# A change to a kernel

A Trainium2 kernel in Tile for eight cores. Each change is traced through the code before it is run; then its result is given, and at the end why.

## The inputs

From the reference program:

~~~python
kernel_name = 'mk_xattn_ffn_d1_seqx_r2_5c1a54'
~~~

The reference program's inputs, by name, type and shape, before any split over the cores:

~~~text
x: bfloat16 [2, 1024, 2048]
ctx_4096: bfloat16 [2, 2048, 2048]
L0_xattn_x1_scale: bfloat16 [1]
L0_xattn_x1_zp: bfloat16 [1]
L0_xattn_x2_scale: bfloat16 [1]
L0_xattn_x2_zp: bfloat16 [1]
L0_ffn_w_gate: bfloat16 [1024, 2048]
L0_ffn_s_wgate: bfloat16 [1024]
L0_ffn_w_up: bfloat16 [1024, 2048]
L0_ffn_s_wup: bfloat16 [1024]
L0_ffn_w_down: bfloat16 [2048, 1024]
L0_ffn_s_wdown: bfloat16 [2048]
L0_ffn_inv_gate: bfloat16 [2048]
L0_ffn_inv_up: bfloat16 [2048]
L0_ffn_inv_inter: bfloat16 [1024]
~~~

## The kernel

This version passes the check below.

~~~python
import concourse.bass as bass
import concourse.tile as tile
from concourse import mybir
from concourse.libnrt import (
    PhysicalAddress,
    get_dma_mask_from_physical,
    logical_to_physical_core_id,
)
from concourse.masks import make_identity
F32 = mybir.dt.float32
F16 = mybir.dt.float16
BF16 = mybir.dt.bfloat16
I16 = mybir.dt.int16
ALU = mybir.AluOpType
ACTF = mybir.ActivationFunctionType
GROUPS = [list(range(8))]
EPS = 1e-5
NT = 10
LAG = 4
def input_shard_spec():
    eight = ("core_a", "core_b", "hbm")
    return {
        "x": ("core_a", ("core_b", "hbm"), None),
        "ctx_4096": ("core_a", None, None),
        "L0_ffn_w_gate": (eight, None),
        "L0_ffn_w_up": (eight, None),
        "L0_ffn_w_down": (eight, None),
    }
def kernel(tc, ins, outs):
    nc = tc.nc
    V, A, T, G = nc.vector, nc.scalar, nc.tensor, nc.gpsimd
    out = outs[0]
    x_d = ins["x"].rearrange("b s d -> (b s) d")
    ctx_d = ins["ctx_4096"].rearrange("b s d -> (b s) d")
    wg_d, wu_d, wd_d = ins["L0_ffn_w_gate"], ins["L0_ffn_w_up"], ins["L0_ffn_w_down"]
    out_v = out.rearrange("b s d -> (b s) d").rearrange("(r t p) c -> t p r c", r=8, t=2)
    P = tc.sbuf_pool(name="persist", bufs=1)
    TP = tc.psum_pool(name="tp", bufs=2)
    ACC = tc.psum_pool(name="acc", bufs=6)
    S4 = tc.sbuf_pool(name="s4", bufs=6)
    SM = tc.sbuf_pool(name="small", bufs=4)
    QT = tc.sbuf_pool(name="qt", bufs=4)
    WGU = tc.sbuf_pool(name="wgu", bufs=1)
    with tc.manual_schedule(), P as P, TP as TP, ACC as ACC, S4 as S4, SM as SM, QT as QT, WGU as WGU:
        x2 = [P.tile([128, 2048], F32, name=f"x2_{t}") for t in range(2)]
        x_t = [x2[t][:, 1024:2048].bitcast(BF16) for t in range(2)]
        raw = P.tile([128, 4], BF16, name="rawsc")
        for i, n in enumerate(("x1_scale", "x2_scale", "x1_zp", "x2_zp")):
            A.dma_start(out=raw[:, i:i + 1], in_=ins["L0_xattn_" + n][:].unsqueeze(0).to_broadcast([128, 1]))
        for h in range(2):
            nc.sync.dma_start(out=x_t[0][:, h * 1024:(h + 1) * 1024], in_=x_d[0:128, h * 1024:(h + 1) * 1024])
        nc.sync.dma_start(out=x_t[1], in_=x_d[128:256, :])
        rg = S4.tile([128, 2048], BF16, name="rg", tag="s4")
        nc.sync.dma_start(out=rg[:], in_=wg_d[:, :])
        bc = {}
        for n in ("inv_gate", "inv_up"):
            bc[n] = P.tile([128, 2048], BF16, name="bc_" + n)
            nc.sync.dma_start(out=bc[n][0:1, :], in_=ins["L0_ffn_" + n][:].unsqueeze(0))
        id16 = P.tile([128, 128], F16, name="id16")
        idb = P.tile([128, 128], BF16, name="idb")
        make_identity(nc, idb[:])
        make_identity(nc, id16[:])
        half = P.tile([128, 1], F32, name="half")
        G.memset(half[:], -0.5)
        ones = P.tile([128, 1], F16, name="ones")
        G.memset(ones[:], 1.0)
        for n in ("inv_gate", "inv_up"):
            G.partition_broadcast(bc[n][:], bc[n][0:1, :])
        sc4 = P.tile([128, 4], F32, name="sc4")
        rs = P.tile([128, 2], F32, name="rs")
        nz1 = P.tile([128, 1], F32, name="nz1")
        s12 = P.tile([128, 1], F32, name="s12")
        nsz = P.tile([128, 1], F32, name="nsz")
        V.tensor_copy(sc4[:], raw[:])
        V.reciprocal(rs[:], sc4[:, 0:2])
        V.tensor_scalar(nz1[:], sc4[:, 2:3], -1.0, None, ALU.mult)
        V.tensor_tensor(s12[:], sc4[:, 0:1], sc4[:, 1:2], ALU.mult)
        V.scalar_tensor_tensor(nsz[:], s12[:], -1.0, sc4[:, 3:4], ALU.mult, ALU.mult)
        rs1, rs2 = rs[:, 0:1], rs[:, 1:2]
        z1, z2 = sc4[:, 2:3], sc4[:, 3:4]
        sh_g = [P.tile([128, 8, 128], BF16, name=f"shg{p}") for p in range(2)]
        sh_u = [P.tile([128, 8, 128], BF16, name=f"shu{p}") for p in range(2)]
        sh_d = [P.tile([128, 4, 2, 128], BF16, name=f"shd{p}") for p in range(2)]
        ab = {n: P.tile([128, 2048], BF16, name="ab_" + n) for n in ("inv_gate", "inv_up")}
        def power(ve):
            r = SM.tile([128, 1], F32, name="rstd", tag="rstd")
            G.tensor_tensor(r[:], ve[:], half[:], ALU.pow)
            return r
        def stats_begin():
            return SM.tile([128, 4, 6], F32, name="st", tag="st")
        def stats_chunk(st, src, c):
            V.bn_stats(st[:, c, :], src[:, c * 512:(c + 1) * 512])
        def stats_end(st):
            mv = SM.tile([128, 2], F32, name="mv", tag="mv")
            V.bn_aggr(mv[:], st[:].rearrange("p a b -> p (a b)"))
            ve = SM.tile([128, 1], F32, name="ve", tag="ve")
            V.tensor_scalar(ve[:], mv[:, 1:2], EPS, None, ALU.add)
            return mv, power(ve)
        def transpose8(q, h, ident, dt):
            ps = TP.tile([128, 8, 128], dt, name="tps", tag="tps")
            for j in range(8):
                k = h * 8 + j
                T.transpose(ps[:, j, :], q[:, k * 128:(k + 1) * 128], ident[:])
            return ps
        def ln1_ab(mv, rstd):
            a = SM.tile([128, 1], F32, name="a", tag="a")
            b = SM.tile([128, 1], F32, name="b", tag="b")
            V.tensor_tensor(a[:], rstd[:], rs1, ALU.mult)
            V.scalar_tensor_tensor(b[:], mv[:, 0:1], -1.0, a[:], ALU.mult, ALU.mult)
            V.tensor_tensor(b[:], b[:], z1, ALU.add)
            return a, b
        x1T = [QT.tile([128, 16, 128], F16, name=f"x1T{t}", tag="qt") for t in range(2)]
        q1 = [S4.tile([128, 2048], F16, name=f"q1_{t}", tag="s4") for t in range(2)]
        def hs(h):
            return slice(h * 1024, (h + 1) * 1024)
        st = stats_begin()
        for c in range(4):
            stats_chunk(st, x_t[0], c)
        mv, rstd = stats_end(st)
        a0, b0 = ln1_ab(mv, rstd)
        for h in range(2):
            V.tensor_scalar(q1[0][:, hs(h)].bitcast(I16), x_t[0][:, hs(h)], a0[:, 0:1], b0[:, 0:1], ALU.mult, ALU.add)
            V.tensor_scalar(q1[0][:, hs(h)], q1[0][:, hs(h)].bitcast(I16), 0.0, 255.0, ALU.max, ALU.min)
        def shard(dst, src):
            for p in range(2):
                ps = transpose8(src, p, idb, BF16)
                A.copy(dst[p][:], ps[:])
        shard(sh_g, rg)
        ps = transpose8(q1[0], 0, id16, F16)
        V.tensor_scalar(x1T[0][:, 0:8, :], ps[:], z1, None, ALU.subtract)
        ps = transpose8(q1[0], 1, id16, F16)
        A.activation(x1T[0][:, 8:16, :], ps[:], ACTF.Identity, bias=nz1[:, 0:1])
        gW = [WGU.tile([128, 8, 8, 128], BF16, name=f"gw{p}") for p in range(2)]
        uW = [WGU.tile([128, 8, 8, 128], BF16, name=f"uw{p}") for p in range(2)]
        CP = tc.sbuf_pool(name="ctxp", bufs=1)
        with CP as CP:
            ctxA, ctxB = [None] * 16, [None] * 16
            def load(k, h):
                if h == 0:
                    ct = CP.tile([128, 1024], F16, name="ctxA", tag="ctxA", bufs=9)
                    ctxA[k] = ct
                else:
                    ct = CP.tile([128, 1024], F16, name=f"ctxB{k}")
                    ctxB[k] = ct
                nc.sync.dma_start(out=ct[:].bitcast(BF16), in_=ctx_d[k * 128:(k + 1) * 128, hs(h)])
            def quant(k, h, on_act):
                ct = (ctxA if h == 0 else ctxB)[k]
                r, i = ct[:].bitcast(BF16), ct[:].bitcast(I16)
                if on_act:
                    A.activation(i, r, ACTF.Identity, scale=rs2, bias=z2)
                else:
                    V.tensor_scalar(i, r, rs2, z2, ALU.mult, ALU.add)
                V.tensor_scalar(ct[:], i, 0.0, 255.0, ALU.max, ALU.min)
            acc0 = [ACC.tile([128, 512], F32, name="acc", tag="acc") for _ in range(4)]
            acc1 = [ACC.tile([128, 512], F32, name="acc", tag="acc") for _ in range(2)]
            def xmm(t, k, cs):
                acc = (acc0, acc1)[t]
                for c in cs:
                    src = ctxA[k] if c < 2 else ctxB[k]
                    T.matmul(acc[c][:], x1T[t][:, k, :], src[:, (c % 2) * 512:(c % 2 + 1) * 512],
                             start=k == 0, stop=k == 15)
            sm1 = SM.tile([128, 2], F32, name="sm1", tag="sm1")
            nm1 = SM.tile([128, 1], F32, name="nm1", tag="nm1")
            mv1 = SM.tile([128, 1], F32, name="mv1", tag="mv1")
            ve1 = SM.tile([128, 1], F32, name="ve", tag="ve")
            A.activation(q1[1][:], x_t[1], ACTF.Identity, accum_out=sm1[:, 0:1])
            for k in range(2):
                load(k, 0)
                load(k, 1)
            quant(0, 0, False)
            V.tensor_scalar(nm1[:], sm1[:, 0:1], -1.0 / 2048, None, ALU.mult)
            V.tensor_scalar(mv1[:], sm1[:, 0:1], 1.0 / 2048, None, ALU.mult)
            A.activation(q1[1][:], x_t[1], ACTF.Square, bias=nm1[:, 0:1], accum_out=sm1[:, 1:2])
            quant(0, 1, False)
            V.tensor_scalar(ve1[:], sm1[:, 1:2], 1.0 / 2048, EPS, ALU.mult, ALU.add)
            r1 = power(ve1)
            quant(1, 0, False)
            a1, b1 = ln1_ab(mv1, r1)
            A.activation(q1[1][:].bitcast(I16), x_t[1], ACTF.Identity, scale=a1[:, 0:1], bias=b1[:, 0:1])
            quant(1, 1, False)
            ru = S4.tile([128, 2048], BF16, name="ru", tag="s4")
            rd = [S4.tile([128, 1024], BF16, name=f"rd{i}", tag="s4") for i in range(2)]
            for k in range(NT):
                if k + 2 < NT:
                    load(k + 2, 0)
                    load(k + 2, 1)
                elif k + 2 == NT:
                    for kk in range(NT, 16):
                        load(kk, 0)
                if k >= 2:
                    if k > 2:
                        quant(k, 0, False)
                        quant(k, 1, True)
                    else:
                        quant(k, 0, False)
                        quant(k, 1, False)
                xmm(0, k, range(4))
                if k == 1:
                    V.tensor_scalar(q1[1][:], q1[1][:].bitcast(I16), 0.0, 255.0, ALU.max, ALU.min)
                    for h in range(2):
                        ps = transpose8(q1[1], h, id16, F16)
                        if h == 0:
                            V.tensor_scalar(x1T[1][:, 0:8, :], ps[:], z1, None, ALU.subtract)
                        else:
                            A.activation(x1T[1][:, 8:16, :], ps[:], ACTF.Identity, bias=nz1[:, 0:1])
                if k >= LAG:
                    xmm(1, k - LAG, range(2))
                if k == NT - 3:
                    for n in ("inv_gate", "inv_up"):
                        V.tensor_scalar(ab[n][:].bitcast(I16), bc[n][:].bitcast(I16), 0x7FFF, None, ALU.bitwise_and)
            for k in range(NT, 16):
                load(k, 1)
                quant(k, 0, k % 2 == 1)
                xmm(0, k, (0, 1))
                if (k - NT) % 2:
                    xmm(1, NT - LAG + (k - NT) // 2, range(2))
            nc.sync.dma_start(out=ru[:], in_=wu_d[:, :])
            for i in range(2):
                nc.sync.dma_start(out=rd[i][:], in_=wd_d[i * 128:(i + 1) * 128, :])
            def evac_x2(t, c, acc):
                sl = slice(c * 512, (c + 1) * 512)
                V.scalar_tensor_tensor(x2[t][:, sl], acc[:], s12[:, 0:1], x_t[t][:, sl], ALU.mult, ALU.add)
            st0 = stats_begin()
            mark = SM.tile([1, 2], F16, name="mark", tag="mark")
            for k in range(NT, 16):
                if k == 14:
                    G.tensor_copy(mark[:], ctxB[k][0:1, 0:2])
                quant(k, 1, k % 3 != 1)
                if k in (11, 12):
                    evac_x2(0, k - 11, acc0[k - 11])
                if k in (13, 14):
                    stats_chunk(st0, x2[0], k - 13)
                xmm(0, k, (2, 3))
                if (k - NT) % 2:
                    xmm(1, NT - LAG + 3 + (k - NT) // 2, range(2))
            COL = tc.collective(replica_groups=GROUPS, alternate_barrier_sems=True, shared_outs=[w[:] for w in gW + uW], sems=4)
            with COL as cc:
                incs = []
                def bcast(p, dst, src):
                    incs.append(cc.remote_dma_broadcast_einops(
                        dst[:].rearrange("p r k i -> p r (k i)"), src[:].rearrange("p k i -> p (k i)"),
                        remote_sem=cc.sems[p], repeat="R p c -> S p R c"))
                for p in range(2):
                    bcast(p, gW[p], sh_g[p])
                k0 = NT - LAG + 6
                for k in range(k0, 16):
                    xmm(1, k, range(2))
                shard(sh_u, ru)
                for p in range(2):
                    bcast(2 + p, uW[p], sh_u[p])
                for c in (2, 3):
                    evac_x2(0, c, acc0[c])
                    stats_chunk(st0, x2[0], c)
                    acc1.append(ACC.tile([128, 512], F32, name="acc", tag="acc"))
                for c in (2, 3):
                    for k in range(16):
                        xmm(1, k, (c,))
                for p in range(4):
                    cc.wait_inc(cc.sems[p], incs[p], acquire=[(gW + uW)[p][:]])
            for p in range(2):
                ps = TP.tile([128, 4, 2, 128], BF16, name="tps", tag="tps")
                for j in range(4):
                    for i in range(2):
                        T.transpose(ps[:, j, i, :], rd[i][:, (p * 4 + j) * 128:(p * 4 + j + 1) * 128], idb[:])
                A.copy(sh_d[p][:], ps[:])
            beta = []
            for t in range(2):
                pr = TP.tile([128, 1], F32, name="pr", tag="tps")
                for k in range(16):
                    T.matmul(pr[:], x1T[t][:, k, :], ones[:], start=k == 0, stop=k == 15)
                bt = P.tile([128, 1], F32, name=f"beta{t}")
                A.activation(bt[:], pr[:], ACTF.Copy, scale=nsz[:, 0:1])
                beta.append(bt)
        WS = (("g", "inv_gate"), ("u", "inv_up"))
        def ln2_head(t, st):
            mv, rstd = stats_end(st)
            nb = SM.tile([128, 1], F32, name="nb", tag="b")
            V.scalar_tensor_tensor(nb[:], mv[:, 0:1], -1.0, rstd[:], ALU.mult, ALU.mult)
            xn = S4.tile([128, 2048], BF16, name="xn", tag="s4")
            an = S4.tile([128, 2048], BF16, name="an", tag="s4")
            A.activation(xn[:, hs(1)], x2[t][:, hs(1)], ACTF.Identity, scale=rstd[:, 0:1], bias=nb[:, 0:1])
            V.tensor_scalar(xn[:, hs(0)], x2[t][:, hs(0)], rstd[:, 0:1], nb[:, 0:1], ALU.mult, ALU.add)
            for h in range(2):
                V.tensor_scalar(an[:, hs(h)].bitcast(I16), xn[:, hs(h)].bitcast(I16), 0x7FFF, None, ALU.bitwise_and)
            return xn, an
        def ln2_scale(an, w, inv):
            q = S4.tile([128, 2048], F16, name="q2" + w, tag="s4")
            mx = SM.tile([128, 1], F32, name="mx", tag="mx")
            V.tensor_tensor_reduce(q[:].bitcast(BF16), an[:], ab[inv][:], 1.0, 0.0, ALU.mult, ALU.max, mx[:])
            sc = SM.tile([128, 1], F32, name="sc", tag="sc" + w)
            rq = SM.tile([128, 1], F32, name="rq", tag="rq")
            V.tensor_scalar(sc[:], mx[:], 1.0 / 127.0, 1e-8, ALU.mult, ALU.max)
            V.reciprocal(rq[:], sc[:])
            return q, sc, rq
        def ln2_q(xn, inv, q, rq):
            for h in range(2):
                xs = S4.tile([128, 1024], F32, name="xs", tag="s4")
                G.tensor_tensor(xs[:], xn[:, hs(h)], bc[inv][:, hs(h)], ALU.mult)
                A.activation(q[:, hs(h)].bitcast(I16), xs[:], ACTF.Copy, scale=rq[:, 0:1])
        def ln2_t(q, name):
            qt = QT.tile([128, 16, 128], F16, name=name, tag="qt")
            for h in range(2):
                V.tensor_copy(q[:, hs(h)], q[:, hs(h)].bitcast(I16))
                ps = transpose8(q, h, id16, F16)
                if h == 0:
                    V.tensor_copy(qt[:, 0:8, :], ps[:])
                else:
                    A.copy(qt[:, 8:16, :], ps[:])
            return qt
        DN = tc.sbuf_pool(name="dn", bufs=1)
        S2 = tc.sbuf_pool(name="s2p", bufs=4)
        with DN as DN, S2 as S2:
            dW = [DN.tile([128, 8, 1024], BF16, name=f"dn{p}") for p in range(2)]
            for n, w in (("s_wgate", 1024), ("s_wup", 1024), ("inv_inter", 1024), ("s_wdown", 2048)):
                bc[n] = DN.tile([128, w], BF16, name="bc_" + n)
            def bc_load():
                for n in ("s_wgate", "s_wup", "inv_inter", "s_wdown"):
                    nc.sync.dma_start(out=bc[n][0:1, :], in_=ins["L0_ffn_" + n][:].unsqueeze(0))
                for n in ("s_wgate", "s_wup", "inv_inter", "s_wdown"):
                    G.partition_broadcast(bc[n][:], bc[n][0:1, :])
            def mm_w(accs, qt, W, k, js):
                for j in js:
                    T.matmul(accs[j][:], qt[:, k, :], W[k // 8][:, 4 * j:4 * j + 4, k % 8, :],
                             start=k == 0, stop=k == 15)
            def new_acc(n):
                return [ACC.tile([128, 512], F32, name="acc", tag="acc") for _ in range(n)]
            def js_(j):
                return slice(j * 512, (j + 1) * 512)
            def inter_g(acc, sc):
                r = []
                for j in range(2):
                    g = S2.tile([128, 512], F32, name="g", tag="s2")
                    V.scalar_tensor_tensor(g[:], acc[j][:], sc[:, 0:1], bc["s_wgate"][:, js_(j)], ALU.mult, ALU.mult)
                    A.activation(g[:], g[:], ACTF.Silu)
                    r.append(g)
                return r
            def inter_u(acc, sc, gs):
                it = S4.tile([128, 1024], F32, name="it", tag="s4")
                mx = SM.tile([128, 2], F32, name="mx2", tag="mx2")
                for j in range(2):
                    u = S2.tile([128, 512], F32, name="u", tag="s2")
                    V.scalar_tensor_tensor(u[:], acc[j][:], sc[:, 0:1], bc["s_wup"][:, js_(j)], ALU.mult, ALU.mult)
                    V.tensor_tensor(u[:], gs[j][:], u[:], ALU.mult)
                    ib = S2.tile([128, 512], BF16, name="ib", tag="s1", bufs=1)
                    V.tensor_scalar(ib[:], u[:], 10.0, -10.0, ALU.min, ALU.max)
                    V.tensor_tensor(it[:, js_(j)], ib[:], bc["inv_inter"][:, js_(j)], ALU.mult)
                    V.tensor_reduce(mx[:, j:j + 1], it[:, js_(j)], mybir.AxisListType.X, ALU.max,
                                    apply_absolute_value=True)
                sc = SM.tile([128, 1], F32, name="sci", tag="sci")
                rq = SM.tile([128, 1], F32, name="rq", tag="rq")
                V.tensor_tensor(sc[:], mx[:, 0:1], mx[:, 1:2], ALU.max)
                V.tensor_scalar(sc[:], sc[:], 1.0 / 127.0, 1e-8, ALU.mult, ALU.max)
                V.reciprocal(rq[:], sc[:])
                q = S2.tile([128, 1024], F16, name="qi", tag="qi", bufs=1)
                for j in range(2):
                    A.activation(q[:, js_(j)].bitcast(I16), it[:, js_(j)], ACTF.Copy, scale=rq[:, 0:1])
                return q, sc
            def inter_t(q):
                qt = QT.tile([128, 8, 128], F16, name="qiT", tag="qt")
                for j in range(2):
                    V.tensor_copy(q[:, js_(j)], q[:, js_(j)].bitcast(I16))
                ps = transpose8(q, 0, id16, F16)
                V.tensor_copy(qt[:], ps[:])
                return qt
            xn0, an0 = ln2_head(0, st0)
            qg0, sg0, rqg0 = ln2_scale(an0, "g", "inv_gate")
            ln2_q(xn0, "inv_gate", qg0, rqg0)
            qu0, su0, rqu0 = ln2_scale(an0, "u", "inv_up")
            st1 = stats_begin()
            evac_x2(1, 0, acc1[0])
            stats_chunk(st1, x2[1], 0)
            tg0 = ln2_t(qg0, "tg0")
            ln2_q(xn0, "inv_up", qu0, rqu0)
            evac_x2(1, 1, acc1[1])
            stats_chunk(st1, x2[1], 1)
            acc = new_acc(2)
            for k in range(12):
                mm_w(acc, tg0, gW, k, (0, 1))
            tu0 = ln2_t(qu0, "tu0")
            for k in range(12, 16):
                mm_w(acc, tg0, gW, k, (0, 1))
            for c in (2, 3):
                evac_x2(1, c, acc1[c])
                stats_chunk(st1, x2[1], c)
            bc_load()
            xn1, an1 = ln2_head(1, st1)
            gs0 = inter_g(acc, sg0)
            COL2 = tc.collective(replica_groups=GROUPS, alternate_barrier_sems=True, shared_outs=[d[:] for d in dW], sems=2)
            with COL2 as cc:
                incs = []
                for p in range(2):
                    incs.append(cc.remote_dma_broadcast_einops(
                        dW[p][:], sh_d[p][:].rearrange("p a b c -> p (a b c)"), remote_sem=cc.sems[p],
                        repeat="R p c -> S p R c"))
                for p in range(2):
                    cc.wait_inc(cc.sems[p], incs[p], acquire=[dW[p][:]])
            qg1, sg1, rqg1 = ln2_scale(an1, "g", "inv_gate")
            ln2_q(xn1, "inv_gate", qg1, rqg1)
            qu1, su1, rqu1 = ln2_scale(an1, "u", "inv_up")
            acc = new_acc(2)
            for k in range(8):
                mm_w(acc, tu0, uW, k, (0, 1))
            for j in range(2):
                for k in range(8, 16):
                    mm_w(acc, tu0, uW, k, (j,))
            tg1 = ln2_t(qg1, "tg1")
            ln2_q(xn1, "inv_up", qu1, rqu1)
            qi0, si0 = inter_u(acc, su0, gs0)
            acc = new_acc(2)
            for j in range(2):
                for k in range(16):
                    mm_w(acc, tg1, gW, k, (j,))
                if j == 0:
                    tu1 = ln2_t(qu1, "tu1")
            ti0 = inter_t(qi0)
            gs1 = inter_g(acc, sg1)
            acc = new_acc(2)
            for j in range(2):
                for k in range(16):
                    mm_w(acc, tu1, uW, k, (j,))
            qi1, si1 = inter_u(acc, su1, gs1)
            RC = [[w[:, 4 * i:4 * i + 4].rearrange("p a k c -> p (a k c)").rearrange("p (r c) -> p r c", r=8)
                   for w in ws for i in range(2)] for ws in (gW, uW)]
            def down(t, c, qt, sc, cc):
                a = new_acc(1)[0]
                for k in range(8):
                    v = dW[k // 4][:].rearrange("p r (k h) -> p r k h", k=4)
                    T.matmul(a[:], qt[:, k, :], v[:, 2 * c:2 * c + 2, k % 4, :], start=k == 0, stop=k == 7)
                sl = js_(c)
                tmp = S2.tile([128, 512], F32, name="otmp", tag="s2")
                V.scalar_tensor_tensor(tmp[:], a[:], sc[:, 0:1], bc["s_wdown"][:, sl], ALU.mult, ALU.mult)
                o = S2.tile([128, 512], BF16, name="o", tag="o", bufs=2)
                V.scalar_tensor_tensor(o[:], tmp[:], beta[t][:, 0:1], x2[t][:, sl], ALU.add, ALU.add)
                r = RC[t][c]
                sem = cc.sems[c]
                for arm in tc.SwitchCoreId([mybir.EngineType.Pool]):
                    rank = arm.logical % 8
                    base = arm.logical - rank
                    dst = logical_to_physical_core_id(base, arm.node_id_4, trn_type="TRN2")
                    if rank:
                        pa = PhysicalAddress.from_phys(dst)
                        cc.remote_dma_fused([bass.RemoteDMATransfer(
                            dma_engine_mask=get_dma_mask_from_physical(arm.pa.phys, dst),
                            srcs=[o[:]],
                            dsts=[bass.Dst(r[:, rank, :], rid=pa.rid, pnc=pa.pnc, write_sem=sem.sem)])])
                    else:
                        if c == 0:
                            cc.wait_entry_barrier(synchronizes=[r])
                        n = 0
                        for q in range(1, 8):
                            src = logical_to_physical_core_id(base + q, arm.node_id_4, trn_type="TRN2")
                            n += bin(get_dma_mask_from_physical(src, dst)).count("1")
                        cc.wait_inc(sem, n, acquire=[r])
                nc.sync.dma_start(out=out_v[t, :, 0, sl], in_=o[:])
                nc.sync.dma_start(out=out_v[t, :, 1:, sl], in_=r[:, 1:, :])
            def out_col(t):
                return tc.collective(replica_groups=GROUPS, alternate_barrier_sems=True, shared_outs=[w[:] for w in (gW, uW)[t]], sems=4)
            with out_col(0) as cc:
                for c in range(4):
                    down(0, c, ti0, si0, cc)
            ti1 = inter_t(qi1)
            with out_col(1) as cc:
                for c in range(4):
                    down(1, c, ti1, si1, cc)
~~~

## The check

Each version is built for the chip and then run in the instruction-level simulator with its race detector on. The run must end, and the outputs must be finite and agree with the reference within bounds. A version can fail by a data race, a semaphore race, a deadlock, NaN or inf, wrong values, a read of memory that it has not written, or a refusal by the build. The simulator fills memory that was never written with NaN and refuses most reads of bytes that still belong to an earlier tile. Tile gives a tile its slot at its first write; tiles of one tag take their slots in the order in which the code first writes them, while other ready work may be reordered; a deadlock over slots is found when the kernel is built.

## Change 1, to the kernel above

~~~diff
--- before.py
+++ after.py
@@ -42,20 +42,26 @@
     QT = tc.sbuf_pool(name="qt", bufs=4)
     WGU = tc.sbuf_pool(name="wgu", bufs=1)
     with tc.manual_schedule(), P as P, TP as TP, ACC as ACC, S4 as S4, SM as SM, QT as QT, WGU as WGU:
+        bc = {}
+        def row(t, n):
+            w = t.shape[-1]
+            nc.sync.dma_start(out=t[0:128:32, :], in_=ins["L0_ffn_" + n][:].unsqueeze(0).to_broadcast([4, w]))
+        def spread(t):
+            v = t[:].bitcast(F32)
+            V.stream_shuffle(v, v, [0] * 32)
         x2 = [P.tile([128, 2048], F32, name=f"x2_{t}") for t in range(2)]
         x_t = [x2[t][:, 1024:2048].bitcast(BF16) for t in range(2)]
+        for h in range(2):
+            nc.sync.dma_start(out=x_t[0][:, h * 1024:(h + 1) * 1024], in_=x_d[0:128, h * 1024:(h + 1) * 1024])
         raw = P.tile([128, 4], BF16, name="rawsc")
         for i, n in enumerate(("x1_scale", "x2_scale", "x1_zp", "x2_zp")):
-            A.dma_start(out=raw[:, i:i + 1], in_=ins["L0_xattn_" + n][:].unsqueeze(0).to_broadcast([128, 1]))
-        for h in range(2):
-            nc.sync.dma_start(out=x_t[0][:, h * 1024:(h + 1) * 1024], in_=x_d[0:128, h * 1024:(h + 1) * 1024])
+            nc.sync.dma_start(out=raw[:, i:i + 1], in_=ins["L0_xattn_" + n][:].unsqueeze(0).to_broadcast([128, 1]))
         nc.sync.dma_start(out=x_t[1], in_=x_d[128:256, :])
         rg = S4.tile([128, 2048], BF16, name="rg", tag="s4")
         nc.sync.dma_start(out=rg[:], in_=wg_d[:, :])
-        bc = {}
         for n in ("inv_gate", "inv_up"):
             bc[n] = P.tile([128, 2048], BF16, name="bc_" + n)
-            nc.sync.dma_start(out=bc[n][0:1, :], in_=ins["L0_ffn_" + n][:].unsqueeze(0))
+            row(bc[n], n)
         id16 = P.tile([128, 128], F16, name="id16")
         idb = P.tile([128, 128], BF16, name="idb")
         make_identity(nc, idb[:])
@@ -64,18 +70,11 @@
         G.memset(half[:], -0.5)
         ones = P.tile([128, 1], F16, name="ones")
         G.memset(ones[:], 1.0)
-        for n in ("inv_gate", "inv_up"):
-            G.partition_broadcast(bc[n][:], bc[n][0:1, :])
         sc4 = P.tile([128, 4], F32, name="sc4")
         rs = P.tile([128, 2], F32, name="rs")
         nz1 = P.tile([128, 1], F32, name="nz1")
         s12 = P.tile([128, 1], F32, name="s12")
         nsz = P.tile([128, 1], F32, name="nsz")
-        V.tensor_copy(sc4[:], raw[:])
-        V.reciprocal(rs[:], sc4[:, 0:2])
-        V.tensor_scalar(nz1[:], sc4[:, 2:3], -1.0, None, ALU.mult)
-        V.tensor_tensor(s12[:], sc4[:, 0:1], sc4[:, 1:2], ALU.mult)
-        V.scalar_tensor_tensor(nsz[:], s12[:], -1.0, sc4[:, 3:4], ALU.mult, ALU.mult)
         rs1, rs2 = rs[:, 0:1], rs[:, 1:2]
         z1, z2 = sc4[:, 2:3], sc4[:, 3:4]
         sh_g = [P.tile([128, 8, 128], BF16, name=f"shg{p}") for p in range(2)]
@@ -117,10 +116,22 @@
         for c in range(4):
             stats_chunk(st, x_t[0], c)
         mv, rstd = stats_end(st)
+        V.tensor_copy(sc4[:], raw[:])
+        V.reciprocal(rs[:], sc4[:, 0:2])
+        V.tensor_scalar(nz1[:], sc4[:, 2:3], -1.0, None, ALU.mult)
+        V.tensor_tensor(s12[:], sc4[:, 0:1], sc4[:, 1:2], ALU.mult)
+        V.scalar_tensor_tensor(nsz[:], s12[:], -1.0, sc4[:, 3:4], ALU.mult, ALU.mult)
         a0, b0 = ln1_ab(mv, rstd)
         for h in range(2):
             V.tensor_scalar(q1[0][:, hs(h)].bitcast(I16), x_t[0][:, hs(h)], a0[:, 0:1], b0[:, 0:1], ALU.mult, ALU.add)
             V.tensor_scalar(q1[0][:, hs(h)], q1[0][:, hs(h)].bitcast(I16), 0.0, 255.0, ALU.max, ALU.min)
+        sm1 = SM.tile([128, 2], F32, name="sm1", tag="sm1")
+        nm1 = SM.tile([128, 1], F32, name="nm1", tag="nm1")
+        mv1 = SM.tile([128, 1], F32, name="mv1", tag="mv1")
+        ve1 = SM.tile([128, 1], F32, name="ve", tag="ve")
+        A.activation(q1[1][:], x_t[1], ACTF.Identity, accum_out=sm1[:, 0:1])
+        A.activation(nm1[:], sm1[:, 0:1], ACTF.Copy, scale=-1.0 / 2048)
+        A.activation(q1[1][:], x_t[1], ACTF.Square, bias=nm1[:, 0:1], accum_out=sm1[:, 1:2])
         def shard(dst, src):
             for p in range(2):
                 ps = transpose8(src, p, idb, BF16)
@@ -159,27 +170,23 @@
                     src = ctxA[k] if c < 2 else ctxB[k]
                     T.matmul(acc[c][:], x1T[t][:, k, :], src[:, (c % 2) * 512:(c % 2 + 1) * 512],
                              start=k == 0, stop=k == 15)
-            sm1 = SM.tile([128, 2], F32, name="sm1", tag="sm1")
-            nm1 = SM.tile([128, 1], F32, name="nm1", tag="nm1")
-            mv1 = SM.tile([128, 1], F32, name="mv1", tag="mv1")
-            ve1 = SM.tile([128, 1], F32, name="ve", tag="ve")
-            A.activation(q1[1][:], x_t[1], ACTF.Identity, accum_out=sm1[:, 0:1])
             for k in range(2):
                 load(k, 0)
                 load(k, 1)
-            quant(0, 0, False)
-            V.tensor_scalar(nm1[:], sm1[:, 0:1], -1.0 / 2048, None, ALU.mult)
-            V.tensor_scalar(mv1[:], sm1[:, 0:1], 1.0 / 2048, None, ALU.mult)
-            A.activation(q1[1][:], x_t[1], ACTF.Square, bias=nm1[:, 0:1], accum_out=sm1[:, 1:2])
-            quant(0, 1, False)
+            V.tensor_scalar(mv1[:], nm1[:], -1.0, None, ALU.mult)
             V.tensor_scalar(ve1[:], sm1[:, 1:2], 1.0 / 2048, EPS, ALU.mult, ALU.add)
             r1 = power(ve1)
-            quant(1, 0, False)
+            quant(0, 0, False)
+            quant(0, 1, False)
             a1, b1 = ln1_ab(mv1, r1)
             A.activation(q1[1][:].bitcast(I16), x_t[1], ACTF.Identity, scale=a1[:, 0:1], bias=b1[:, 0:1])
+            quant(1, 0, False)
             quant(1, 1, False)
             ru = S4.tile([128, 2048], BF16, name="ru", tag="s4")
             rd = [S4.tile([128, 1024], BF16, name=f"rd{i}", tag="s4") for i in range(2)]
+            COL = tc.collective(replica_groups=GROUPS, alternate_barrier_sems=True,
+                                shared_outs=[w[:] for w in gW + uW], sems=4)
+            cc = COL.__enter__()
             for k in range(NT):
                 if k + 2 < NT:
                     load(k + 2, 0)
@@ -205,6 +212,8 @@
                             A.activation(x1T[1][:, 8:16, :], ps[:], ACTF.Identity, bias=nz1[:, 0:1])
                 if k >= LAG:
                     xmm(1, k - LAG, range(2))
+                if k in (NT - 4, NT - 3):
+                    spread(bc[("inv_gate", "inv_up")[k - NT + 4]])
                 if k == NT - 3:
                     for n in ("inv_gate", "inv_up"):
                         V.tensor_scalar(ab[n][:].bitcast(I16), bc[n][:].bitcast(I16), 0x7FFF, None, ALU.bitwise_and)
@@ -233,30 +242,29 @@
                 xmm(0, k, (2, 3))
                 if (k - NT) % 2:
                     xmm(1, NT - LAG + 3 + (k - NT) // 2, range(2))
-            COL = tc.collective(replica_groups=GROUPS, alternate_barrier_sems=True, shared_outs=[w[:] for w in gW + uW], sems=4)
-            with COL as cc:
-                incs = []
-                def bcast(p, dst, src):
-                    incs.append(cc.remote_dma_broadcast_einops(
-                        dst[:].rearrange("p r k i -> p r (k i)"), src[:].rearrange("p k i -> p (k i)"),
-                        remote_sem=cc.sems[p], repeat="R p c -> S p R c"))
-                for p in range(2):
-                    bcast(p, gW[p], sh_g[p])
-                k0 = NT - LAG + 6
-                for k in range(k0, 16):
-                    xmm(1, k, range(2))
-                shard(sh_u, ru)
-                for p in range(2):
-                    bcast(2 + p, uW[p], sh_u[p])
-                for c in (2, 3):
-                    evac_x2(0, c, acc0[c])
-                    stats_chunk(st0, x2[0], c)
-                    acc1.append(ACC.tile([128, 512], F32, name="acc", tag="acc"))
-                for c in (2, 3):
-                    for k in range(16):
-                        xmm(1, k, (c,))
-                for p in range(4):
-                    cc.wait_inc(cc.sems[p], incs[p], acquire=[(gW + uW)[p][:]])
+            incs = []
+            def bcast(p, dst, src):
+                incs.append(cc.remote_dma_broadcast_einops(
+                    dst[:].rearrange("p r k i -> p r (k i)"), src[:].rearrange("p k i -> p (k i)"),
+                    remote_sem=cc.sems[p], repeat="R p c -> S p R c"))
+            for p in range(2):
+                bcast(p, gW[p], sh_g[p])
+            k0 = NT - LAG + 6
+            for k in range(k0, 16):
+                xmm(1, k, range(2))
+            shard(sh_u, ru)
+            for p in range(2):
+                bcast(2 + p, uW[p], sh_u[p])
+            for c in (2, 3):
+                evac_x2(0, c, acc0[c])
+                stats_chunk(st0, x2[0], c)
+                acc1.append(ACC.tile([128, 512], F32, name="acc", tag="acc"))
+            for c in (2, 3):
+                for k in range(16):
+                    xmm(1, k, (c,))
+            for p in range(4):
+                cc.wait_inc(cc.sems[p], incs[p], acquire=[(gW + uW)[p][:]])
+            COL.__exit__(None, None, None)
             for p in range(2):
                 ps = TP.tile([128, 4, 2, 128], BF16, name="tps", tag="tps")
                 for j in range(4):
@@ -315,9 +323,10 @@
                 bc[n] = DN.tile([128, w], BF16, name="bc_" + n)
             def bc_load():
                 for n in ("s_wgate", "s_wup", "inv_inter", "s_wdown"):
-                    nc.sync.dma_start(out=bc[n][0:1, :], in_=ins["L0_ffn_" + n][:].unsqueeze(0))
-                for n in ("s_wgate", "s_wup", "inv_inter", "s_wdown"):
-                    G.partition_broadcast(bc[n][:], bc[n][0:1, :])
+                    row(bc[n], n)
+            def bc_spread(*names):
+                for n in names:
+                    spread(bc[n])
             def mm_w(accs, qt, W, k, js):
                 for j in js:
                     T.matmul(accs[j][:], qt[:, k, :], W[k // 8][:, 4 * j:4 * j + 4, k % 8, :],
@@ -383,8 +392,6 @@
                 evac_x2(1, c, acc1[c])
                 stats_chunk(st1, x2[1], c)
             bc_load()
-            xn1, an1 = ln2_head(1, st1)
-            gs0 = inter_g(acc, sg0)
             COL2 = tc.collective(replica_groups=GROUPS, alternate_barrier_sems=True, shared_outs=[d[:] for d in dW], sems=2)
             with COL2 as cc:
                 incs = []
@@ -394,6 +401,9 @@
                         repeat="R p c -> S p R c"))
                 for p in range(2):
                     cc.wait_inc(cc.sems[p], incs[p], acquire=[dW[p][:]])
+            xn1, an1 = ln2_head(1, st1)
+            bc_spread("s_wgate")
+            gs0 = inter_g(acc, sg0)
             qg1, sg1, rqg1 = ln2_scale(an1, "g", "inv_gate")
             ln2_q(xn1, "inv_gate", qg1, rqg1)
             qu1, su1, rqu1 = ln2_scale(an1, "u", "inv_up")
@@ -403,6 +413,7 @@
             for j in range(2):
                 for k in range(8, 16):
                     mm_w(acc, tu0, uW, k, (j,))
+            bc_spread("s_wup", "inv_inter")
             tg1 = ln2_t(qg1, "tg1")
             ln2_q(xn1, "inv_up", qu1, rqu1)
             qi0, si0 = inter_u(acc, su0, gs0)
@@ -418,6 +429,7 @@
             for j in range(2):
                 for k in range(16):
                     mm_w(acc, tu1, uW, k, (j,))
+            bc_spread("s_wdown")
             qi1, si1 = inter_u(acc, su1, gs1)
             RC = [[w[:, 4 * i:4 * i + 4].rearrange("p a k c -> p (a k c)").rearrange("p (r c) -> p r c", r=8)
                    for w in ws for i in range(2)] for ws in (gW, uW)]
~~~

### Trace

**Step 1. The hunks in order.**
- Head: `bc` moves up. `row` DMAs a vector to partitions 0, 32, 64, 96. `spread` is an in-place `V.stream_shuffle` on an F32 view. The `raw` DMAs move from the ACT queue to the sync queue, behind the loads of `x_t[0]`.
- Both `G.partition_broadcast` calls for `inv_gate` and `inv_up` go. The five vector ops that make `sc4, rs, nz1, s12, nsz` move below `stats_end`.
- `sm1, nm1, mv1, ve1` and both accumulating activations move ahead of `shard(sh_g, rg)`. `nm1` is made on ACT and `mv1` from `nm1`.
- The first four `quant` calls keep their order but move relative to the statistics ops. `COL` is entered before the `NT` loop by `__enter__` and left by `__exit__`.
- Spreads are added at k = 6 and 7. The old `with COL` body is dedented.
- `bc_load` uses `row`, and `bc_spread` is new. COL2 moves ahead of `ln2_head(1, st1)`. Spreads of `s_wgate`, then `s_wup` and `inv_inter`, then `s_wdown` are inserted.

**Step 2. Shapes in `row`.** For `inv_gate`, `w = 2048`. The destination `t[0:128:32, :]` is [4, 2048] and the source is [1, 2048] broadcast to [4, 2048]. The partition step of 32 is in dim 0, where the Trainium skill's SBUF and DMA pages want partitions to be stepped. This is a DMA, so the one-row step required of compute operands does not apply. The source repeats and the destination names each element once. For `s_wgate` both sides are [4, 1024], and for `s_wdown` [4, 2048].

**Step 3. Does the shuffle fill all partitions?** `V.stream_shuffle(v, v, [0] * 32)` takes lane 0 of each 32. Partitions 0-31 get partition 0, 32-63 get 32, 64-95 get 64, 96-127 get 96. All four sources were written by `row`. The views are [128, 1024] F32 for 2048 BF16, and [128, 512] for 1024. Both operands are in SBUF and start at partition 0. The F32 view moves BF16 pairs. The exponent comes from the upper BF16 of the pair, so an ordinary scale gives an ordinary float and no integer conversion occurs. In place, source and destination coincide element for element. The shuffle runs at 1x, so no second port runs half a row ahead.

**Step 4. Does the shuffle read unwritten bytes?** It reads partitions 1-31, 33-63, 65-95 and 97-127 before anything has written them. For `inv_gate` these are NaN fill in pool `persist`. The mask selects none of these lanes, so no NaN reaches the result. For the DN tiles the bytes previously held data of pool `ctxp`, and only four partitions are written by `row`. Would the read be refused as another tile's data? Tile gives the whole tile its slot at its first write, and that write is the `row` DMA, which precedes the shuffle. On that reading the bytes belong to the new tile. If ownership or written state is tracked per partition and every input lane counts as read, this is a G. The printed lines do not settle it, so it stays as the main residue.

**Step 5. Are DN spreads ordered against old readers?** The `row` DMA is the first write and must wait for the release of the overlapped ctx tiles. The shuffle waits on the DMA through its RAW dependency. Its writes to the other partitions thus follow the release.

**Step 6. Is each spread ahead of its reader?** At k = 6, `k - NT + 4 = 0` picks `inv_gate`. At k = 7 the index is 1, `inv_up`. The `ab` ops follow in the same trip k = 7, under `if k == NT - 3`. At k = 5 and 8 nothing happens. `G.tensor_tensor(... bc[inv] ...)` in `ln2_q` comes much later. `bc_spread("s_wgate")` precedes `inter_g(acc, sg0)`. `s_wup` and `inv_inter` precede `inter_u(acc, su0, gs0)`. `s_wdown` precedes the first `down`. Each name has a spread.

**Step 7. Scalars.** `sc4` and `rs` are now written after `stats_end`, but their first readers outside these five ops are in `ln1_ab` (`rs1`, `z1`) just below. `nz1` is first read by the activation for `x1T[0][:, 8:16, :]`, later still. `rs1` and the others are only slices made early. `half` is memset before `power`.

**Step 8. Statistics of tile 1.** `nm1 = sm1[:,0] * (-1/2048)` by Copy with an immediate scale, and `mv1 = -nm1` is the mean. `Square` with bias `nm1` sums (x-mean)². `ve1 = sum/2048 + EPS`. The values match the former ones. Could ACT read `sm1` stale? The accumulator column is written by the preceding ACT instruction, and the Trainium skill's Vector page warns that this is unsafe without a semaphore. Tile records it as a RAW dependency on the tile and emits the wait. `ln1_ab(mv1, r1)` reads `mv[:, 0:1]`, and `mv1` is [128, 1].

**Step 9. Slots of `s4` (six).** First writes are rg, q1_0, q1_1, ru, rd0, rd1: six tiles, six slots. The early write of `q1[1]` needs no release. It waits only for the `x_t[1]` load, which sync issues without depending on ACT. Tags `a`, `b`, `ve`, `rstd` have four slots and have seen two tiles at this point.

**Step 10. Quant order.** `quant(0,0)`, `quant(0,1)`, then `ln1_ab`, then `quant(1,0)` and `quant(1,1)`. Loads for k = 0, 1 precede them. `xmm(0, 0, ...)` and `xmm(0, 1, ...)` follow all four.

**Step 11. COL held open.** Enter comes before k = 0. `gW` and `uW` live in `WGU`, with bufs=1 and no earlier tile, so an early ready signal exposes no live bytes. Sends still come after the loops, when `sh_g` has been written. The Pool instruction between is `G.tensor_copy(mark...)` at k = 14. It waits for a sync DMA load of `ctxB[14]`, which needs no later Pool work. No cycle arises. `sems=4` and the four `wait_inc` calls are unchanged, and `__exit__` comes after them, still inside `CP`. The barrier sequence COL, COL2, out 0, out 1 is unchanged, so alternation holds.

**Step 12. COL2 earlier.** Its sources `sh_d` are written by `A.copy` before DN opens. Its targets `dW` may overlay ctx. The last ctx matmuls (`c` in (2, 3)) are upstream of `evac_x2(1, c, acc1[c])`, which sits before COL2 in the code, and the slot release plus entry barrier guard the remote write. Pool then blocks in the waits, and `power` for `ln2_head(1)` queues behind them. Peers' sends need `sh_d`, their own Pool queue up to COL2 and the entry barrier. That queue holds `ln2_q` work for tile 0, which needs no peer beyond COL. No circular wait appears.

**Step 13. PSUM.** `acc` with six slots is first written in the same order, and `inter_g(acc, sg0)` still precedes the next `new_acc(2)` in the code. Banks and start flags are untouched.

**Step 14. Weighing.** No certain fault was found. The riskiest new access is the read of 124 unwritten partitions in `V.stream_shuffle(v, v, [0] * 32)`, above all for the DN tiles over ctx. The mask, which picks lane 0 only, and the prior `row` write that claims the tile close it as far as the printed lines go. The forecast is a pass, with G as the alternative.

Verdict before the run: it passes the check (chance of passing: 70 in 100).

### Result

The version read memory that it had not written, or went out of bounds.

~~~text
concourse.bass_interp.WorkerFailure: Worker process crashed during simulation: 1 (exit code 1), 2 (exit code 1), 3 (exit code 1), 4 (exit code 1), 5 (exit code 1), 6 (exit code 1), 7 (exit code 1), 8 (exit code 1)
Worker 1 raised RuntimeError: Attempt to read data for sbuf tensor bc_inv_gate_129 (id: 10) accessed memory that's partially uninitialized
(The other workers' errors are in this exception's `raised`, and on stderr.)
~~~

## Trying a fix

Step 4 found it: `V.stream_shuffle(v, v, [0] * 32)` reads all 128 lanes of `bc_inv_gate`, `row` writes four, and the message calls the tile partially uninitialized. All six tiles share both helpers. A whole-tile write inside `row`, ahead of its DMA, covers every one and keeps the shuffle.

~~~diff
--- before.py
+++ after.py
@@ -46,4 +46,5 @@
         def row(t, n):
             w = t.shape[-1]
+            G.memset(t[:].bitcast(F32), 0.0)
             nc.sync.dma_start(out=t[0:128:32, :], in_=ins["L0_ffn_" + n][:].unsqueeze(0).to_broadcast([4, w]))
         def spread(t):
~~~

The memset writes every byte that the shuffle reads; the DMA overwrites four rows after it, and the mask spreads only those. For the DN tiles the memset becomes the first write and waits for the ctx release, with no peer needed beyond COL. No tile is added. The remaining risk is a fault hidden so far, in `COL` held open across the loop or in the earlier COL2; the trace's steps 11 and 12 make that unlikely. Chance of passing: 80 in 100.

The patched version passed the check.

The run confirms that writing the whole tile ahead of the `row` DMA ends the refusal; the patched version was not run on a chip. The memset quiets the check: mask entries of 0 give the same shuffle result. Given up is part of Pool's relief: six memsets stand where six `G.partition_broadcast` calls were, and each `row` DMA waits for one. `V.memset` in `row` would keep these six writes off Pool; that form was not run.

## Why change 1 failed

The deciding rule is the check's refusal of a read of unwritten memory. The run shows that it covers every byte of the input operand, whether or not the mask selects its lane. Before the change, `G.partition_broadcast(bc[n][:], bc[n][0:1, :])` read only the written row and wrote the others.

A chip would read leftover bytes in the unselected lanes and overwrite them. The Trainium skill's GPSIMD page describes the shuffle as a permute or broadcast without reduction, which supports this, but no chip run shows it.

The trace in hindsight. Step 4 asked the right question and counted the right partitions, then answered it with "The mask selects none of these lanes, so no NaN reaches the result". That settles the value, not the check. The step then turned to slot ownership and the DN tiles over ctx, and left the case as a residue. The refusal came on a tile of the pool `persist`, with no earlier tile involved. Step 14 ranked the DN tiles highest and closed the access by the mask and by "the prior `row` write that claims the tile"; claiming a slot writes no bytes outside the four partitions.

The printed code and the check's stated rule gave strong grounds for a failure: `t[0:128:32, :]` against `t[:]`, with the removed `G.partition_broadcast` the only former writer of the other rows. That unselected lanes count as read was left for the run to show.

Step 12 said that Pool "blocks in the waits". Here `cc.wait_inc` without `block_collective=True` itself holds no engine; later accesses of `dW` wait. Its conclusion of no cycle agrees with the run of the patched version.

To carry over. When a full-tile broadcast is replaced by a strided load plus an in-place shuffle, compare the partitions written with those the shuffle's input operand covers. Lanes that the mask ignores still count as read for the simulator.
